# Batch-0 setup: the order of the query-weight fold, the token split and the logit/transpose operand on ScalarE, VectorE and TensorE

A Trainium2 kernel in raw Bass, reviewed for correctness before it was run.

## The reference

~~~python
import numpy as np
import jax
import jax.numpy as jnp
def _softmax(x, axis=-1):
    return jax.nn.softmax(x, axis=axis)
def _gelu(x):
    return jax.nn.gelu(x, approximate=True)
def _silu(x):
    return jax.nn.silu(x)
def _sigmoid(x):
    return jax.nn.sigmoid(x)
def _layernorm(x, axis=-1, eps=1e-05):
    m = jnp.mean(x, axis=axis, keepdims=True)
    v = jnp.var(x, axis=axis, keepdims=True)
    return (x - m) / jnp.sqrt(v + eps)
def _scatter_add(tgt, idx, src, axis=0):
    return tgt.at[idx].add(src)
def _segment_sum(src, seg, n):
    return jax.ops.segment_sum(src, seg, n)
kernel_name = 'mk_seq_postln_d1_jaxref_r8_bf8921'
def setup_inputs(seed: int=0):
    np.random.seed(seed)
    _w = jnp.asarray
    def _L0_attn_setup():
        import jax, jax.numpy as jnp
        import numpy as np
        DIM = 128
        HEADS = 16
        DIM_HEAD = 64
        key = jax.random.key(seed)
        ks = jax.random.split(key, 6)
        inner = HEADS * DIM_HEAD
        s = lambda fan_in: 1.0 / np.sqrt(fan_in)
        return {'x': jax.random.normal(ks[0], (4, 512, DIM), dtype=jnp.float32), 'W_qkv': jax.random.normal(ks[1], (DIM, inner * 3), dtype=jnp.float32) * s(DIM), 'W_f': jax.random.normal(ks[2], (DIM_HEAD, DIM_HEAD), dtype=jnp.float32) * s(DIM_HEAD), 'b_f': jax.random.normal(ks[3], (DIM_HEAD,), dtype=jnp.float32) * 0.01, 'W_out': jax.random.normal(ks[4], (inner, DIM), dtype=jnp.float32) * s(inner), 'b_out': jax.random.normal(ks[5], (DIM,), dtype=jnp.float32) * 0.01}
    _L0_attn_in = _L0_attn_setup()
    def _L0_ffn_setup():
        import jax, jax.numpy as jnp
        import numpy as np
        NUM_EXPERTS = 8
        TOP_K = 2
        key = jax.random.key(seed)
        ks = jax.random.split(key, 6)
        B, S, D, F = (2, 256, 128, 512)
        E = NUM_EXPERTS
        sd = 1.0 / np.sqrt(D)
        sf = 1.0 / np.sqrt(F)
        return {'x': jax.random.normal(ks[0], (B, S, D), dtype=jnp.float32), 'gate_w': jax.random.normal(ks[1], (E, D), dtype=jnp.float32) * sd, 'w1': jax.random.uniform(ks[2], (F, E, D), dtype=jnp.float32, minval=-sd, maxval=sd), 'b1': jax.random.uniform(ks[3], (E, F), dtype=jnp.float32, minval=-sd, maxval=sd), 'w2': jax.random.uniform(ks[4], (D, E, F), dtype=jnp.float32, minval=-sf, maxval=sf), 'b2': jax.random.uniform(ks[5], (E, D), dtype=jnp.float32, minval=-sf, maxval=sf)}
    _L0_ffn_in = _L0_ffn_setup()
    _d = {'L0_attn_x': _L0_attn_in['x'], 'L0_attn_W_qkv': _L0_attn_in['W_qkv'], 'L0_attn_W_f': _L0_attn_in['W_f'], 'L0_attn_b_f': _L0_attn_in['b_f'], 'L0_attn_W_out': _L0_attn_in['W_out'], 'L0_attn_b_out': _L0_attn_in['b_out'], 'L0_ffn_gate_w': _L0_ffn_in['gate_w'], 'L0_ffn_w1': _L0_ffn_in['w1'], 'L0_ffn_b1': _L0_ffn_in['b1'], 'L0_ffn_w2': _L0_ffn_in['w2'], 'L0_ffn_b2': _L0_ffn_in['b2']}
    _x0 = _d['L0_attn_x']
    _d['L0_attn_x'] = jax.random.normal(jax.random.fold_in(jax.random.key(seed), 1), (8, 512, 128), dtype=_x0.dtype)
    del _x0
    return _d
def reference(L0_attn_x, L0_attn_W_qkv, L0_attn_W_f, L0_attn_b_f, L0_attn_W_out, L0_attn_b_out, L0_ffn_gate_w, L0_ffn_w1, L0_ffn_b1, L0_ffn_w2, L0_ffn_b2):
    def _L0_attn_ref(x, W_qkv, W_f, b_f, W_out, b_out):
        import jax, jax.numpy as jnp
        import numpy as np
        DIM = 128
        HEADS = 16
        DIM_HEAD = 64
        B, N, C = x.shape
        H, D = (HEADS, DIM_HEAD)
        qkv = x @ W_qkv
        q, k, v = jnp.split(qkv, 3, axis=-1)
        reshape = lambda t: t.reshape(B, N, H, D).transpose(0, 2, 1, 3)
        q, k, v = (reshape(q), reshape(k), reshape(v))
        fmap = lambda t: jax.nn.relu(t @ W_f + b_f)
        q = fmap(q)
        k = fmap(k)
        kv = jnp.einsum('bhnd,bhne->bhde', k, v)
        out = jnp.einsum('bhnd,bhde->bhne', q, kv)
        k_sum = k.sum(axis=2)
        normalizer = jnp.einsum('bhnd,bhd->bhn', q, k_sum)
        out = out / (normalizer[..., None] + 1e-06)
        out = out.transpose(0, 2, 1, 3).reshape(B, N, H * D)
        return out @ W_out + b_out
    def _L0_ffn_ref(x, gate_w, w1, b1, w2, b2):
        import jax, jax.numpy as jnp
        import numpy as np
        NUM_EXPERTS = 8
        TOP_K = 2
        logits = jnp.einsum('bsd,ed->bse', x, gate_w)
        probs = jax.nn.softmax(logits, axis=-1)
        topk_probs, topk_idx = jax.lax.top_k(probs, TOP_K)
        oh = jax.nn.one_hot(topk_idx, NUM_EXPERTS, dtype=x.dtype)
        h = jnp.einsum('bsd,fed,bske->bskf', x, w1, oh)
        h = h + jnp.take(b1, topk_idx, axis=0)
        h = jax.nn.gelu(h)
        y = jnp.einsum('bskf,def,bske->bskd', h, w2, oh)
        y = y + jnp.take(b2, topk_idx, axis=0)
        out = jnp.sum(y * topk_probs[..., None], axis=-2)
        return out
    x = L0_attn_x
    x = _layernorm(x + _L0_attn_ref(x, L0_attn_W_qkv, L0_attn_W_f, L0_attn_b_f, L0_attn_W_out, L0_attn_b_out), axis=-1)
    x = _layernorm(x + _L0_ffn_ref(x, L0_ffn_gate_w, L0_ffn_w1, L0_ffn_b1, L0_ffn_w2, L0_ffn_b2), axis=-1)
    return x
_drawn_inputs = setup_inputs
def setup_inputs(seed=0):
    import zlib
    import numpy as np
    out = dict(_drawn_inputs(seed))
    spreads = {}
    factors = {'L0_attn_b_f': 8.0, 'L0_attn_b_out': 4.464, 'L0_ffn_b1': 7.025, 'L0_ffn_b2': 4.959}
    for name, (base, spread) in spreads.items():
        noise = np.random.default_rng([zlib.crc32(name.encode()), seed]).standard_normal(out[name].shape)
        drawn = base * np.exp(spread * noise) if base else spread * noise
        out[name] = jnp.asarray(drawn.astype(out[name].dtype))
    for name, factor in factors.items():
        out[name] = (out[name] * factor).astype(out[name].dtype)
    return out
~~~

## The kernel before

This version passed the check below.

Parts that the change does not touch are left out, as marked.

~~~python
from contextlib import ExitStack
import numpy as np
import concourse.bass as bass
from concourse import mybir
ALU = mybir.AluOpType
ACT = mybir.ActivationFunctionType
AX_X = mybir.AxisListType.X
F32 = mybir.dt.float32
F32R = mybir.dt.float32r
BF16 = mybir.dt.bfloat16
I32 = mybir.dt.int32
U32 = mybir.dt.uint32
ds = bass.ds
P = 128
D = 128
B, S = 8, 512
N = B * S
TILES = S // P
H, DH = 16, 64
HD = H * DH
CH = HD // P
E, F = 8, 512
FC = F // P
TOPK = 2
PIECES = TILES * TOPK
BLK = 256
NBLK = (N * TOPK + E * (BLK - 1)) // BLK
REGION = N + BLK
SAFE = 6
EARLY = -(-(SAFE * S * TOPK - E * (BLK - 1)) // BLK)
LATE = NBLK - EARLY
ERAS = (4, SAFE, B - 1, B)
def whole(batches):
    return (batches * S * TOPK + E * (BLK - 1)) // BLK
NEEDS = [max(EARLY + E, whole(4)) if g < 4 else whole(6) if g < 6 else whole(g + 1) for g in range(B)]
FETCH = {30: 0, 31: 1, 33: 2, 34: 3, 37: 4, 38: 5}
STAT_AT = {**{28 + q: (q,) for q in range(8)}, 37: (8,), 38: (9,), 39: (10,), 40: (11, 12, 13)}
CHAIN_AT = {36: (0, 4, 0), 37: (0, 4, 1), 40: (4, 7, None)}
NORM_AT = {38: 0}
PAIRED = 8
RELAYED = (3, *(2 for _ in range(1, B - 1)), CH)
COPIES = 8
HALVED = NBLK - 2
ROW = D + 4
XS_ROWS = E * REGION + BLK
NOWHERE = E * REGION
LN_EPS = 1e-5
NORM_EPS = 1e-6
RSQRT_SEED = float(0x5F3759DF)
SLOTS = 6
ROW_SLOTS = 10
KT_SLOTS = 4
W_ROW = 2 * F + FC + D
SPLIT_AT = {1: ((0, 2), (1, 5)), **{b: ((b, 3),) for b in range(2, B)}}
W_SLOTS = 8
_C = {}
_at = 0
for _name, _n in (("ident", P), ("tri", P), ("ones", P), ("mask", CH * 32), ("iota", E), ("dest", B * TILES * TOPK),
                  ("first", E), ("block", NBLK), ("step", 16), ("turn", len(ERAS) * E), ("take", 2), ("spread", HD)):
    _C[_name] = (_at, _at + _n)
    _at += _n
C_COLS = _at
QUAD = 32
def shape_constants():
# ... lines 65 to 69 left out
    p = np.arange(P)
    put("ident", np.eye(P))
    put("tri", p[:, None] < p[None, :])
    put("ones", np.ones((P, P)))
# ... lines 74 to 87 left out
def program(nc, x, xT, wqkvT, wf, bf, wout, bout, gwT, w12, consts, out):
    ctx = ExitStack()
    with ctx:
        def sb(name, shape, dt=F32):
            return ctx.enter_context(nc.sbuf_tensor(name, shape, dt))
        def pb(name, shape, dt=F32):
            return ctx.enter_context(nc.psum_tensor(name, shape, dt))
        def sem(name):
            return ctx.enter_context(nc.semaphore(name))
        wb = nc.dram_tensor("expert_weights", [E, P, W_ROW], F32, kind="Internal").ap()
        xs = nc.dram_tensor("expert_rows", [XS_ROWS, ROW], F32, kind="Internal").ap()
        rs = nc.dram_tensor("normalisers", [CH, 2, COPIES, S], F32, kind="Internal").ap()
        ys = nc.dram_tensor("expert_results", [TOPK * N, D], F32, kind="Internal").ap()
        cst = sb("cst", [P, _C["spread"][0]])
        def con(name, rows=P):
            lo, hi = _C[name]
            return cst[0:rows, lo:hi]
# ... lines 105 to 128 left out
        gw = sb("gw", [P, E])
        turn_gate = sb("turn_gate", [P, P + E])
        ones_b = sb("ones_b", [P, P], BF16)
        tri_b = sb("tri_b", [P, P], BF16)
# ... lines 133 to 213 left out
        def result_at(n, t):
            return psX2[bank_of(n)][:, 0:D] if n >= HALVED and t else psY2[bank_of(n)][:, t, :]
        def before(n):
            return n if n <= PAIRED else n - 1
        in_ident, in_bf, in_c, in_fold, in_x0, in_x, in_small = (
            sem(n) for n in ("in_ident", "in_bf", "in_c", "in_fold", "in_x0", "in_x", "in_small"))
        cleared, zero_ready, filled = (sem(n) for n in ("cleared", "zero_ready", "filled"))
        cast, fold_pe, fold_hi, fold_lo, mean_pe, gwc_ready = (
            sem(n) for n in ("cast", "fold_pe", "fold_hi", "fold_lo", "mean_pe", "gwc_ready"))
        xT_h, xT_l, x_h, x_l = (sem(n) for n in ("xT_h", "xT_l", "x_h", "x_l"))
        kT_pe, kT_done, kr_pe, k_h, k_l, q_pe, q_done, g_pe, g_done, m_pe, m_first, m_second = (
# ... lines 225 to 246 left out
        N_STEPS, LN_STEPS, ST_STEPS, ROUTE_STEPS = 3, 12, 2 * TILES, 23
        TOP_AT, HOT_AT = 11, 14
# ... lines 249 to 373 left out
        FEW = 2
# ... lines 375 to 385 left out
                    j, k = i // TOPK, i % TOPK
                    pool.indirect_dma_start(xs, bass.IndirectOffsetOnAxis(ap=pos_2[o % 2][:, j, k:k + 1], axis=0),
                                            rows_2[o % 2][:, j, k, :], None).then_inc(scattered_2[o % 2] if o < SAFE else scattered_last[o - SAFE], 16)
            def normalise(c, p):
                pool.wait_ge(bc_in[c], arrivals(c, p))
                if c >= 4:
                    pool.wait_ge(o_pe, CH * p + c - 3)
                pool.tensor_tensor(qn[:, c % 4, :], q_act[:, c, :], copies_at(c, p), ALU.mult).then_inc(qn_copied, 1)
            pool.wait_ge(xT_h, 1)
            low(xT_lo[:, :], xT_raw[:, 0:S], xT_hi[:, :]).then_inc(xT_l, 1)
            for b in range(B + 1):
                if b < B:
                    pool.wait_ge(x_h, b + 1)
                    low(x_lo[:, :, :], x_raw[:, b * TILES:(b + 1) * TILES, :], x_hi[:, :, :]).then_inc(x_l, 1)
                if b >= 2:
                    scatter(b - 2, range(FEW))
                if 1 <= b < B:
                    for c in range(RELAYED[b - 1], CH):
                        normalise(c, b - 1)
                if b >= 2:
                    if b == B:
                        pool.wait_ge(o_pe, CH * (b - 1) + 4)
                    scatter(b - 2, range(FEW, PIECES))
                if b + 1 < B:
                    pool.wait_ge(xT_h, b + 2)
                    low(xT_lo[:, :], xT_raw[:, (b + 1) * S:(b + 2) * S], xT_hi[:, :]).then_inc(xT_l, 1)
            def store(n):
                u, r = n % SLOTS, n % ROW_SLOTS
                for c in range(2):
                    pool.wait_ge((e_y1, e_y)[c], n + 1)
                    pool.indirect_dma_start(ys, bass.IndirectOffsetOnAxis(ap=xrow[r][:, c, D:D + 1].bitcast(I32), axis=0),
                                            yrow[u][:, c, :], None, bounds_check=TOPK * N - 1, oob_is_err=False).then_inc(e_out[r], 16)
            for n in range(NBLK):
                if 4 <= n < 4 + PIECES // 2:
                    scatter(B - 1, (2 * (n - 4), 2 * (n - 4) + 1))
                store(n)
            pool.wait_ge(f_last[1], 16)
            pool.tensor_tensor(pair[B - 1][:, 2:, 0, :], pair[B - 1][:, 2:, 0, :], pair[B - 1][:, 2:, 1, :], ALU.add).then_inc(f_pool, 1)
        @block.tensor
        def _(pe):
            mm = pe.matmul
            def three(outp, a_hi, a_lo, b_hi, b_lo, start=True, stop=True):
                mm(outp, a_hi, b_hi, start=start, stop=False)
                mm(outp, a_hi, b_lo, start=False, stop=False)
                return mm(outp, a_lo, b_hi, start=False, stop=stop)
            pe.wait_ge(zero_ready, 1)
            for _ in range(10):
                mm(psS[:, 0:P], zeros[:, 0, 0:P], zeros[:, 0, 0:P], start=True, stop=True)
            pe.wait_ge(in_fold, 48)
            for c in range(CH):
                last = mm(psA[:, 1, c * P:(c + 1) * P], wqkvT_sb[:, CH + c, :], wfd[:, :], start=True, stop=True)
                if c % 4 == 3:
                    last.then_inc(fold_pe, 1)
            def fold_queries():
                pe.wait_ge(in_fold_q, 16)
                for c in range(CH):
                    last = mm(psG[:, c // 4, c % 4 * P:(c % 4 + 1) * P], wqkvT_sb[:, c, :], wfd[:, :], start=True, stop=True)
                last.then_inc(fold_pe, 1)
            def gate_mean():
                pe.wait_ge(in_c, 16)
                pe.wait_ge(in_small, 32)
                mm(psS[:, 0:E], con("ones"), gw[:, :], start=True, stop=True).then_inc(mean_pe, 1)
            def fold_values():
                pe.wait_ge(in_fold_v, 48)
                pe.wait_ge(cast, 6)
                for cc in range(CH):
                    if cc == 2:
                        pe.wait_ge(gwc_ready, 2)
                    if cc == 4:
                        pe.wait_ge(fold_lo, 3)
                    last = mm((psO, psS, psG[:, 0, :], psG[:, 1, :])[cc // 2][:, cc % 2 * 256:(cc % 2 + 1) * 256],
                              wqkvT_sb[:, 2 * CH + cc, :], woutd[:, cc, :, :], start=True, stop=True)
                    if cc % 2:
                        last.then_inc(fold_pe, 1)
            def logits(p):
                pe.wait_ge(zT_done, p + 1)
                pe.wait_ge(route, ROUTE_STEPS * p)
                for j in range(TILES):
                    last = mm(z_at[j], zT[:, j * P:(j + 1) * P], turn_gate[:, :], start=True, stop=True)
                last.then_inc(z_pe, 1)
            def ranks(o):
                pe.wait_ge(route, ROUTE_STEPS * o + HOT_AT)
                pe.wait_ge(x1_done, TILES * (o + 1))
                mm(psS_c[:, :, :], tri_b[:, :], hot_sum[:, :, :], start=True, stop=False)
                for j in range(TILES):
                    last = mm(psS_c[:, j + 1:, :], ones_b[:, :], hot_sum[:, j:j + 1, :].broadcast_to([P, TILES - j, E]),
                              start=False, stop=j == TILES - 1)
                last.then_inc(c_pe, 1)
            def attention(b):
                cur, prev = b < B, 1 <= b <= B
                p = b - 1
                def keys(c):
                    if c == 0:
                        pe.wait_ge(xT_l, b + 1)
                    if c >= 2:
                        pe.wait_ge(kT_done, CH * b + c - 1)
                    if b == 0 and c % 4 == 0:
                        pe.wait_ge(fold_lo, 1 + c // 4)
                    at = slice(c * P, (c + 1) * P)
                    three(bankA[c % 2], wk_hi[:, at], wk_lo[:, at], xT_hi[:, :], xT_lo[:, :]).then_inc(kT_pe, 1)
                def turn_keys(c):
                    pe.wait_ge(kT_done, CH * b + c + 1)
                    if c == 0 and prev:
                        pe.wait_ge(m_first, b)
                    if c == 0 and b == 0:
                        pe.wait_ge(in_ident, 16)
                    if c == 1 and prev:
                        pe.wait_ge(m_second, b)
                    if c == 1 and b == 0:
                        pe.wait_ge(fold_lo, 2)
                    if c >= 2:
                        pe.wait_ge(k_l, CH * b + c - 1)
                    for t in range(TILES):
                        at = slice(t * P, (t + 1) * P)
                        last = pe.transpose(bankA[2 + c % 2][:, at], kT[:, (CH * b + c) % KT_SLOTS, at], con("ident"))
                    last.then_inc(kr_pe, 1)
                def spread_norm(c):
                    if c == 0:
                        pe.wait_ge(r_l, p + 1)
                        pe.wait_ge(spread_ready, 1)
                    if c < 2:
                        pe.wait_ge(g_done, 2 * (p + 1))
                    else:
                        pe.wait_ge(qn_done, spread_upto(p) + c - 1)
                    mm(psG[:, c % 2, :], spread[:, c, :], r_hl[:, :], start=True, stop=True).then_inc(bc_pe, 1)
                def output(c):
                    if c == 0:
                        pe.wait_ge(m_first, b)
                        pe.wait_ge(x1_done, TILES * p)
                    if c == CH // 2:
                        pe.wait_ge(m_second, b)
                    if cur and c >= RELAYED[p]:
                        pe.wait_ge(qn_copied, copied_upto(p) + c - RELAYED[p] + 1)
                    else:
                        pe.wait_ge(qn_done, spread_upto(p) + c + 1)
# ... lines 521 to 569 left out
                for c in range(CH):
                    if cur and c and c + 1 < CH:
                        keys(c + 1)
                    if prev and c + 1 < RELAYED[p]:
                        spread_norm(c + 1)
                    if cur:
                        turn_keys(c)
                    if b == 0 and c == 2:
                        fold_queries()
                    if b == 0 and c == 3:
                        gate_mean()
                    if b == B and c == CH - 1:
                        turn_rows(0)
                    if prev and c >= behind:
                        output(c - behind)
                if prev:
# ... lines 586 to 606 left out
            def turn_rows(n):
# ... lines 608 to 612 left out
                for c in range(2):
                    last = pe.transpose(psX2[bank_of(n)][:, c * P:(c + 1) * P], xrow[n % ROW_SLOTS][:, c, 0:D], con("ident"))
                last.then_inc(e_T, 1)
            def choose(n):
# ... lines 617 to 632 left out
            def second_layer(n, expert):
# ... lines 634 to 637 left out
                for t in range(2):
                    for c in range(FC):
                        last = mm(result_at(n, t), hT[v][:, c, t * P:(t + 1) * P], w2_all[:, ds(expert * (FC * D) + c * D, D)], start=c == 0, stop=c == FC - 1)
                    if n >= HALVED and t == 0:
                        last.then_inc(e_half, 1)
                last.then_inc(e_down, 1)
# ... lines 644 to 659 left out
        def _(act):
# ... lines 661 to 668 left out
            act.wait_ge(zero_ready, 1)
            act.activation(warm[:, 0:1], zeros[:, 0, 0:1], ACT.Copy).then_inc(warmed, 1)
            act.wait_ge(in_x0, 16)
            hi(xT_hi[:, :], xT_raw[:, 0:S]).then_inc(xT_h, 1)
            for i in range(2):
                act.wait_ge(fold_pe, i + 1)
                hi(wk_hi[:, i * 512:(i + 1) * 512], psA[:, 1, i * 512:(i + 1) * 512]).then_inc(fold_hi, 1)
            act.wait_ge(in_bf, 32)
            def exponents(o):
                act.wait_ge(route, ROUTE_STEPS * o + TOP_AT)
                act.activation(tope[:, :, :], topd[:, :, :], ACT.Exp).then_inc(exp_done, 1)
            def fill(o):
                if o >= 2:
                    act.wait_ge(scattered_2[o % 2], 16 * TILES * TOPK * (o // 2))
                act.wait_ge(x1_done, TILES * (o + 1))
                hi(rows_2[o % 2][:, :, :, 0:D], x1[:, o * TILES:(o + 1) * TILES, None, :].broadcast_to([P, TILES, TOPK, D]), scale=0.5).then_inc(filled_rows, 1)
            def first_norm(p):
                act.wait_ge(route, ROUTE_STEPS * p + 2)
                for j in range(TILES):
                    act.activation(x1[:, p * TILES + j, :], z_at[j][:, 0:D], ACT.Identity,
                                   bias=ln[:, 3, j:j + 1], scale=ln[:, 1, j:j + 1]).then_inc(x1_done, 1)
            def attention(b):
                cur, prev = b < B, 1 <= b <= B
                p = b - 1
                def key(c):
                    act.wait_ge(kT_pe, CH * b + c + 1)
                    n = CH * b + c
                    if n >= KT_SLOTS:
                        act.wait_ge(kr_pe, n - KT_SLOTS + 1)
                        act.wait_ge(ksum_done, (n - KT_SLOTS) // 2 + 1)
                    hi(kT[:, n % KT_SLOTS, :], bankA[c % 2], ACT.Relu, bias=bf_col[:, 0:1]).then_inc(kT_done, 1)
                def key_hi(c):
                    act.wait_ge(kr_pe, CH * b + c + 1)
                    if c == 0:
                        act.wait_ge(g_pe, 2 * b)
                    hi(k_hi[:, :, c * P:(c + 1) * P], bankA[2 + c % 2].rearrange("p (t d) -> p t d", d=P)).then_inc(k_h, 1)
                def query(c):
                    act.wait_ge(q_pe, CH * b + c + 1)
                    if b == 0 and c == 6:
                        act.wait_ge(spread_ready, 1)
                    if prev:
                        act.wait_ge(n_pe, b)
                        if c >= RELAYED[p]:
                            act.wait_ge(qn_copied, copied_upto(p) + c - RELAYED[p] + 1)
                        else:
                            act.wait_ge(qn_done, spread_upto(p) + c + 1)
                    hi(q_act[:, c, :], bankA[c % 4], ACT.Relu, bias=bf_col[:, 0:1]).then_inc(q_done, 1)
                def tokens_hi():
                    if b == 0:
                        act.wait_ge(in_xr0, 16)
                    act.wait_ge(g_pe, 2 * b)
                    hi(x_hi[:, :, :], x_raw[:, b * TILES:(b + 1) * TILES, :]).then_inc(x_h, 1)
                if cur:
                    key(0)
                    if b:
                        tokens_hi()
                for c in range(CH):
                    if cur and c + 1 < CH:
                        key(c + 1)
                    if cur:
                        key_hi(c)
                    for ex, at in SPLIT_AT.get(b, ()):
                        if c == at:
                            act.wait_ge(in_w1[ex % 2], 16 * (ex // 2 + 1))
                            if ex >= 2:
                                act.wait_ge(w1_out[ex % 2], 16 * (ex // 2))
                            hi(w1_split[ex % 2][:, 0:F], w1_raw[ex % 2]).then_inc(w1_h, 1)
                    if b == 0 and c == 4:
                        act.wait_ge(fold_pe, 3)
                        hi(wq_hi[:, :], psG[:, :, :].rearrange("p a s -> p (a s)")).then_inc(fold_hi, 1)
                    if b == 0 and c == 5:
                        tokens_hi()
                if cur:
                    for c in range(CH):
                        query(c)
                if cur:
                    if prev:
                        first_norm(p)
                    if b + 1 < B:
                        if b == 0:
                            act.wait_ge(in_x, 32)
                        act.wait_ge(q_pe, CH * (b + 1))
                        hi(xT_hi[:, :], xT_raw[:, (b + 1) * S:(b + 2) * S]).then_inc(xT_h, 1)
                    if prev:
                        exponents(p)
                    def gram_copy(h):
                        act.wait_ge(g_pe, 2 * b + h + 1)
                        if h == 0:
                            act.wait_ge(m_pe, 2 * b)
                        hi(gm[:, h * 512:(h + 1) * 512], psG[:, h, :]).then_inc(g_done, 1)
                    def norm_half(h):
                        half = slice(h * S // 2, (h + 1) * S // 2)
                        act.wait_ge(n_step, N_STEPS * b + 2 + h)
                        hi(r_hi[:, half], rn[:, 1, half]).then_inc(r_h, 1)
                        hi(r_rest[:, half], rn[:, 1, half], scale=con("take")[:, 1:2]).then_inc(r_h, 1)
                    gram_copy(0)
                    if prev:
                        fill(p)
                    act.wait_ge(r_l, b)
                    norm_half(0)
                    if b == B - 1:
                        norm_half(1)
                    gram_copy(1)
                    if b < B - 1:
                        norm_half(1)
                    act.wait_ge(m_pe, 2 * b + 1)
                    act.wait_ge(o_pe, CH * b)
                    hi(mixed[:, 0:CH // 2, :], bankA[2].rearrange("p (c d) -> p c d", d=D)).then_inc(m_first, 1)
            for b in range(B + 1):
                attention(b)
            act.activation(warm[:, 1:2], zeros[:, 0, 0:1], ACT.Gelu_apprx_tanh).then_inc(warmed, 1)
            def last_norm(g):
                act.wait_ge(f_ln, LN_STEPS * (1 if g < 4 else 2 if g < B - 1 else 3))
                some = TILES if g < B - 1 else 2
                for t in range(some):
                    i = g * TILES + t
                    act.activation(pair[g][:, t, 1, :], pair[g][:, t, 0, :], ACT.Identity,
                                   bias=ln[:, 3, i:i + 1], scale=ln[:, 1, i:i + 1]).then_inc(f_norm, 1)
                act.wait_ge(f_norm, TILES * g + some)
                act.dma_start(out_v[:, g * TILES:g * TILES + some, :], pair[g][:, 0:some, 1, :]).then_inc(f_out[g], 16)
            def gelu(n):
                v, u = n % 2, n % W_SLOTS
                act.wait_ge(e_w[u], 16 * (n // W_SLOTS) + 16)
                for c in range(FC):
                    act.wait_ge(e_up, FC * n + c // 2 * 2 + 2)
                    if c == 0 and n >= 2:
                        act.wait_ge(e_down, n - 1)
                    act.activation(hT[v][:, c, :], psH[v][:, c, :], ACT.Gelu_apprx_tanh,
                                   bias=w_raw[u][:, 2 * F + c:2 * F + c + 1]).then_inc(e_gelu, 1)
            for n in range(NBLK + 1):
                if n < NBLK:
                    act.wait_ge(e_T, n + 1)
                    if n >= 2:
                        act.wait_ge(e_up, FC * (n - 1))
                    v = n % 2
                    hi(xT_hi[:, v * BLK:(v + 1) * BLK], psX2[bank_of(n)], scale=2.0).then_inc(e_Th, 1)
                if n >= 1:
                    gelu(n - 1)
# ... lines 807 to 816 left out
        def _(dve):
# ... lines 818 to 844 left out
            for i in range(2):
                dve.wait_ge(fold_hi, i + 1)
                at_ = slice(i * 512, (i + 1) * 512)
                lo(wk_lo[:, at_], psA[:, 1, at_], wk_hi[:, at_]).then_inc(fold_lo, 1)
            first_ = con("first", 1)
            tb = Steps(dve, tab_step, 0)
            def remember(i):
# ... lines 852 to 875 left out
            def gone(cum, n, k):
                table_ = (past if n == EARLY else late_past)[0][:, 0:n * k].rearrange("p (n k) -> p n k", k=k)
                tb(dve.tensor_tensor(table_, cum[:, None, 16:16 + k].broadcast_to([1, n, k]),
                                     con("block", 1)[:, 0:n, None].broadcast_to([1, n, k]), ALU.is_le))
                tb.wait()
            def weighted(by, n, k):
# ... lines 882 to 888 left out
            def write_table(lo_, n):
                tb(dve.scalar_tensor_tensor(tab[:, 2, 0:n], con("block", 1)[:, 0:n], float(BLK), tab[:, 1, 0:n], ALU.mult, ALU.add))
                tb.wait()
                dve.tensor_copy(tabi[:, 0, lo_:lo_ + n], tab[:, 0, 0:n]).then_inc(table, 1)
                dve.tensor_scalar(tabi[:, 1, lo_:lo_ + n], tab[:, 2, 0:n], at_row[:, 0:1], float(NOWHERE), ALU.add, ALU.min).then_inc(table, 1)
            def early_table(part):
# ... lines 895 to 910 left out
                if part == 3:
                    weighted(con("turn", 1), EARLY, 2 * E)
                    summed(0, EARLY, 2 * E)
                if part == 4:
# ... lines 915 to 917 left out
            def late_table(part):
# ... lines 919 to 940 left out
                if part == 3:
                    weighted(con("turn", 1), LATE, n)
                if part == 4:
                    summed(0, LATE, n)
# ... lines 945 to 949 left out
            class Router:
# ... lines 951 to 961 left out
                def mark(self):
# ... lines 963 to 966 left out
                    step(dve.tensor_tensor(hot[:, :, :, :].rearrange("p t k e -> p (t k) e"),
                                           con("iota")[:, None, :].broadcast_to([P, TILES * TOPK, E]),
                                           topf[:, :, :].rearrange("p t k -> p (t k)")[:, :, None].broadcast_to([P, TILES * TOPK, E]),
                                           ALU.is_equal))
                    step.wait()
                    step(dve.tensor_tensor(hot_sum[:, 0:TILES, :], hot[:, :, 0, :], hot[:, :, 1, :], ALU.add))
                def weigh(self):
# ... lines 974 to 983 left out
                    step(dve.tensor_copy(rows_2[o % 2][:, :, :, D].bitcast(I32),
                                         con("dest")[:, o * TILES * TOPK:(o + 1) * TILES * TOPK].rearrange("p (t k) -> p t k", k=TOPK)))
                def place(self):
                    step, o = self.step, self.o
# ... lines 988 to 1004 left out
                wait_alone(dve, st.which, st.n)
                for j in range(TILES):
                    st(dve.bn_aggr(mv[:, j, :], stats[:, j, :]))
                st.wait()
            def scale_logits(p):
                norm_steps(Steps(dve, ln_step, LN_STEPS * p), slice(0, TILES))
                dve.wait_ge(ln_step, LN_STEPS * (p + 1))
                some = TILES - 1
                dve.tensor_tensor(logit[:, 0:some, :], psO_l, ln[:, 1, 0:some][:, :, None].broadcast_to([P, some, E]),
                                  ALU.mult).then_inc(route, 1)
                dve.tensor_tensor(logit[:, some, :], z_at[some][:, D:], ln[:, 1, some:TILES].broadcast_to([P, E]),
                                  ALU.mult).then_inc(route, 1)
            def rows_low(n):
                at = slice(n % 2 * BLK, (n % 2 + 1) * BLK)
                dve.wait_ge(e_Th, n + 1)
                dve.scalar_tensor_tensor(xT_lo[:, at], psX2[bank_of(n)], 2.0, xT_hi[:, at].bitcast(F32), ALU.mult, ALU.subtract).then_inc(e_Tl, 1)
            def attention(b):
                cur, prev = b < B, 1 <= b <= B
                p = b - 1
                router = routers[p] if cur and prev else None
                def normalise(c):
                    dve.wait_ge(bc_pe, spread_upto(p) + c + 1)
                    if c >= 4:
                        dve.wait_ge(o_pe, CH * p + c - 3)
                    dve.tensor_tensor(qn[:, c % 4, :], q_act[:, c, :], psG[:, c % 2, :], ALU.mult).then_inc(qn_done, 1)
                def key_lo(c):
                    dve.wait_ge(k_h, CH * b + c + 1)
                    at = slice(c * P, (c + 1) * P)
                    lo(k_lo[:, :, at], bankA[2 + c % 2].rearrange("p (t d) -> p t d", d=P), k_hi[:, :, at]).then_inc(k_l, 1)
                def column_sums(i):
                    n = CH * b + 2 * i
                    dve.wait_ge(kT_done, n + 2)
                    if i == 0:
                        dve.wait_ge(ks_done, b)
                    dve.tensor_reduce(ksum[:, 2 * i:2 * i + 2], kT[:, n % KT_SLOTS:n % KT_SLOTS + 2, :], AX_X, ALU.add).then_inc(ksum_done, 1)
                def mixed_second(b):
                    dve.wait_ge(m_pe, 2 * b + 2)
                    dve.wait_ge(o_pe, CH * b)
                    dve.tensor_copy(mixed[:, CH // 2:, :], bankA[3].rearrange("p (c d) -> p c d", d=D)).then_inc(m_second, 1)
                for c in range(CH):
                    if prev and (b == B or c < RELAYED[p]):
                        normalise(c)
                    if b == B and c == 2:
                        mixed_second(B - 1)
                    if b == B and c == 3:
                        routers[B - 2].weigh()
                    if b == B and c == 5:
                        routers[B - 2].place()
                    if cur and c:
                        key_lo(c - 1)
                    if cur and c % 2 and (c < CH // 2 or b == B - 1):
                        column_sums(c // 2)
                    if b == B - 1 and c % 2 == 0:
                        early_table(c // 2)
                    for ex, at in SPLIT_AT.get(b, ()):
                        if c == at + 1:
                            dve.wait_ge(w1_h, ex + 1)
                            lo(w1_split[ex % 2][:, F:], w1_raw[ex % 2], w1_split[ex % 2][:, 0:F]).then_inc(w1_l, 1)
                    if b == 0 and c == 4:
                        dve.wait_ge(in_c, 16)
                        dve.wait_ge(in_ident, 16)
                        dve.tensor_copy(ones_b[:, :], con("ones")).then_inc(cast, 1)
                        dve.tensor_copy(tri_b[:, :], con("tri")).then_inc(cast, 1)
                        dve.tensor_copy(base[:, :], con("first")).then_inc(cast, 1)
                    if b == 0 and c == 6:
                        dve.wait_ge(mean_pe, 1)
                        dve.wait_ge(in_small, 32)
                        dve.tensor_copy(turn_gate[:, 0:P], con("ident")).then_inc(gwc_ready, 1)
                        dve.scalar_tensor_tensor(turn_gate[:, P:], psS[:, 0:E], -1.0 / D, gw[:, :], ALU.mult, ALU.add).then_inc(gwc_ready, 1)
                        dve.wait_ge(fold_hi, 3)
                        lo(wq_lo[:, :], psG[:, :, :].rearrange("p a s -> p (a s)"), wq_hi[:, :]).then_inc(fold_lo, 1)
                if cur:
                    key_lo(CH - 1)
                if b == 0:
                    for i, src in enumerate((psO[:, :], psS[:, :], psG[:, 0, :], psG[:, 1, :])):
                        dve.wait_ge(fold_pe, 4 + i)
                        dve.tensor_copy(vo[:, i * 512:(i + 1) * 512], src).then_inc(fold_lo, 1)
                    dve.wait_ge(in_spread, 16)
                    dve.tensor_copy(spread[:, :, :], spread_raw[:, :, :]).then_inc(spread_ready, 1)
                if b == B:
                    rows_low(0)
                if prev:
                    dve.wait_ge(o_pe, CH * b)
                    dve.scalar_tensor_tensor(zT[:, :], psO[:, :], bout_col[:, 0:1], xT_raw[:, p * S:(p + 1) * S],
                                             ALU.add, ALU.add).then_inc(zT_done, 1)
                if b < B - 1:
                    for i in range(CH // 4, CH // 2):
                        column_sums(i)
                if cur:
                    dve.wait_ge(ksum_done, CH // 2 * (b + 1))
                    dve.wait_ge(n_pe, b)
                    dve.tensor_tensor(ksd[:, :, :], con("mask").rearrange("p (c h) -> p c h", h=QUAD),
                                      ksum[:, :, None].broadcast_to([P, CH, QUAD]), ALU.mult).then_inc(ks_done, 1)
                if b == B - 1:
                    early_table(4)
                if cur and prev:
                    means(p)
                    scale_logits(p)
                    router.pick()
                if cur:
                    dve.wait_ge(n_pe, b + 1)
                    ns = Steps(dve, n_step, N_STEPS * b)
                    ns(dve.tensor_scalar(rn[:, 0, :], psG[:, 1, :], NORM_EPS, None, ALU.add))
                    if prev:
                        router.mark()
                    ns.wait()
                    for h in range(2):
                        half = slice(h * S // 2, (h + 1) * S // 2)
                        ns(dve.reciprocal(rn[:, 1, half], rn[:, 0, half]))
                    if 1 <= b < B - 1:
                        router.weigh()
                        router.place()
                    dve.wait_ge(r_h, 4 * (b + 1))
                    dve.scalar_tensor_tensor(r_hl[:, :], r_hi[:, :].bitcast(F32), con("take")[:, 0:1], r_rest[:, :],
                                             ALU.mult, ALU.add).then_inc(r_l, 1)
                    if b < B - 1:
                        mixed_second(b)
            routers = [Router(o) for o in range(B)]
            for b in range(B + 1):
                attention(b)
            def result(n):
                u, r = n % SLOTS, n % ROW_SLOTS
                dve.wait_ge(e_down, n + 1)
                if n >= SLOTS:
                    dve.wait_ge(e_out[(n - SLOTS) % ROW_SLOTS], 32 * ((n - SLOTS) // ROW_SLOTS + 1))
                dve.tensor_tensor(yrow[u][:, :, :], psY2[bank_of(n)], b2_bc[n % W_SLOTS], ALU.add).then_inc(e_y0, 1)
                dve.wait_ge(e_y0, n + 1)
                for c in range(2):
                    dve.scalar_tensor_tensor(yrow[u][:, c, :], yrow[u][:, c, :], xrow[r][:, c, D + 1:D + 2], xrow[r][:, c, 0:D],
                                             ALU.mult, ALU.add).then_inc((e_y1, e_y)[c], 1)
            def last_result(n, c):
                k = 2 * (n - HALVED) + c
                u, r = n % SLOTS, n % ROW_SLOTS
                dve.wait_ge((e_half, e_down)[c], (n - HALVED + 1, n + 1)[c])
                dve.wait_ge(e_out[(n - SLOTS) % ROW_SLOTS], 32 * ((n - SLOTS) // ROW_SLOTS + 1))
                dve.tensor_tensor(yrow[u][:, c, :], result_at(n, c), b2_bc[n % W_SLOTS][:, c, :], ALU.add).then_inc(e_y0, 1)
                dve.wait_ge(e_y0, HALVED + k + 1)
                dve.scalar_tensor_tensor(yrow[u][:, c, :], yrow[u][:, c, :], xrow[r][:, c, D + 1:D + 2], xrow[r][:, c, 0:D],
                                         ALU.mult, ALU.add).then_inc((e_y1, e_y)[c], 1)
            def last_means(g, tiles, arrived):
                dve.wait_ge(arrived, 16)
                at = slice(tiles[0], tiles[-1] + 1)
                dve.tensor_tensor(pair[g][:, at, 0, :], pair[g][:, at, 0, :], pair[g][:, at, 1, :], ALU.add).then_inc(f_sum, 1)
                dve.wait_ge(f_sum, 2 * g + tiles[0] // 2 + 1)
                st = Steps(dve, f_stats, 2 * (g * TILES + tiles[0]))
# ... lines 1150 to 1206 left out
def kernel(L0_attn_x, L0_attn_W_qkv, L0_attn_W_f, L0_attn_b_f, L0_attn_W_out, L0_attn_b_out,
# ... lines 1208 to 1224 left out
    args = {n: nc.dram_tensor(n, a.shape, mybir.dt.from_np(a.dtype), kind="ExternalInput").ap() for n, a in arrays.items()}
    out = nc.dram_tensor("out", (B, S, D), F32, kind="ExternalOutput").ap()
# ... lines 1227 to 1230 left out
~~~

## The change

The change shortens the critical path of the first batch. ScalarE rounds the folded query weights one chunk earlier and splits the token rows at the last chunk, so the fold reaches VectorE sooner. VectorE postpones the identity half of `turn_gate`, which only the later `logits` matmuls read, until the folded values have been copied out of PSUM. TensorE's reuse of `psS` then waits only for the centred gate weights that read it.

~~~diff
--- before.py
+++ after.py
@@ -449,9 +449,9 @@
                 pe.wait_ge(in_fold_v, 48)
                 pe.wait_ge(cast, 6)
                 for cc in range(CH):
                     if cc == 2:
-                        pe.wait_ge(gwc_ready, 2)
+                        pe.wait_ge(gwc_ready, 1)
                     if cc == 4:
                         pe.wait_ge(fold_lo, 3)
                     last = mm((psO, psS, psG[:, 0, :], psG[:, 1, :])[cc // 2][:, cc % 2 * 256:(cc % 2 + 1) * 256],
                               wqkvT_sb[:, 2 * CH + cc, :], woutd[:, cc, :, :], start=True, stop=True)
@@ -732,12 +732,12 @@
                             act.wait_ge(in_w1[ex % 2], 16 * (ex // 2 + 1))
                             if ex >= 2:
                                 act.wait_ge(w1_out[ex % 2], 16 * (ex // 2))
                             hi(w1_split[ex % 2][:, 0:F], w1_raw[ex % 2]).then_inc(w1_h, 1)
-                    if b == 0 and c == 4:
+                    if b == 0 and c == 3:
                         act.wait_ge(fold_pe, 3)
                         hi(wq_hi[:, :], psG[:, :, :].rearrange("p a s -> p (a s)")).then_inc(fold_hi, 1)
-                    if b == 0 and c == 5:
+                    if b == 0 and c == CH - 1:
                         tokens_hi()
                 if cur:
                     for c in range(CH):
                         query(c)
@@ -1068,9 +1068,8 @@
                         dve.tensor_copy(base[:, :], con("first")).then_inc(cast, 1)
                     if b == 0 and c == 6:
                         dve.wait_ge(mean_pe, 1)
                         dve.wait_ge(in_small, 32)
-                        dve.tensor_copy(turn_gate[:, 0:P], con("ident")).then_inc(gwc_ready, 1)
                         dve.scalar_tensor_tensor(turn_gate[:, P:], psS[:, 0:E], -1.0 / D, gw[:, :], ALU.mult, ALU.add).then_inc(gwc_ready, 1)
                         dve.wait_ge(fold_hi, 3)
                         lo(wq_lo[:, :], psG[:, :, :].rearrange("p a s -> p (a s)"), wq_hi[:, :]).then_inc(fold_lo, 1)
                 if cur:
@@ -1078,8 +1077,9 @@
                 if b == 0:
                     for i, src in enumerate((psO[:, :], psS[:, :], psG[:, 0, :], psG[:, 1, :])):
                         dve.wait_ge(fold_pe, 4 + i)
                         dve.tensor_copy(vo[:, i * 512:(i + 1) * 512], src).then_inc(fold_lo, 1)
+                    dve.tensor_copy(turn_gate[:, 0:P], con("ident")).then_inc(gwc_ready, 1)
                     dve.wait_ge(in_spread, 16)
                     dve.tensor_copy(spread[:, :, :], spread_raw[:, :, :]).then_inc(spread_ready, 1)
                 if b == B:
                     rows_low(0)
~~~

## The check

The check is the build for the chip, then a run in the instruction-level simulator with its race detector on. The run must end, and the outputs must be finite and agree with the reference within bounds. The ways it can end:

A. it passes
B. a data race: two accesses to the same memory (SBUF, PSUM or DRAM) that nothing orders, a PSUM bank conflict among them
C. a semaphore race: a wait that different increments can meet, or an increment or clear that is not ordered with a wait and can change what the wait sees
D. deadlock or hang: instructions wait on each other for ever, whether the build finds the cycle, the simulator stops, or the run times out
E. NaN or inf turns up in an output or on the way
F. wrong values: finite, but they differ from the reference by more than the check allows
G. a read of memory that was never written or still holds another tile's data, or an access out of bounds
H. the build refuses the kernel: no space, an operand or instruction that the hardware rules do not allow, or a check of the builder such as low-precision accumulation
I. the chip stops the program with an error

## The review, before the run

**`turn_gate[:, 0:P]`: least trusted.** VectorE writes it after the `vo` copies, and TensorE reads it in `logits(p)`. Before the change, `pe.wait_ge(gwc_ready, 2)` in `fold_values` ordered the two explicitly. Now no visible wait asks for the second increment.

What remains is `pe.wait_ge(zT_done, p + 1)`. For p = 0 that increment comes from a VectorE instruction in `attention(1)`, many instructions after the copy. `pe.wait_ge(spread_ready, 1)` also covers an instruction right behind the copy.

VectorE's queue is strict FIFO, so completion of a later instruction implies the copy is done. The kernel already relies on this for TensorE, where only `last` carries the increment. The self-waits on VectorE, such as `dve.wait_ge(e_y0, n + 1)`, guard overlap inside one pipeline, which is a different matter. If the detector credits only the instruction that increments, this is a race.

**`gwc_ready` counts.** There are still two increments. The first is now the `scalar_tensor_tensor` that reads `psS[:, 0:E]`, which is exactly what must finish before `cc == 2` writes `psS`. The second follows the wait for `fold_pe` 7, which TensorE reaches only after passing its wait for 1. The copy therefore cannot satisfy that wait. Leaving the wait at 2 would have been a cycle; 1 is not.

**`psG` and `wq_hi` at c = 3.**
- TensorE issues `fold_queries()` after `turn_keys(2)`.
- ScalarE at c = 3 first runs `key(4)` and `key_hi(3)`, which need `kT_pe` 5 and `kr_pe` 4. TensorE issues both after `fold_queries`, so `act.wait_ge(fold_pe, 3)` adds no cycle.
- TensorE's `keys(4)` needs `kT_done` 3 and `fold_lo` 2, neither of which lies behind the new `wq_hi`.
- VectorE reads `psG` only after `dve.wait_ge(fold_hi, 3)`.
- TensorE rewrites `psG` at `cc == 4` only after `pe.wait_ge(fold_lo, 3)`.
- No two engines can meet on those banks. `gate_mean` meanwhile writes `psS`.

**Token split at c = 7.** `x_h` 1 comes later, and Pool waits for it before `x_lo`. Pool has already produced `xT_lo` for batch 0, which is what `keys(0)` needs.

No wait on `x_l` appears in the visible TensorE chunk loop or its `keys` and `turn_keys` helpers. One before the loop would have hung the previous version too. ScalarE reaches `tokens_hi()` after `key_hi(7)`, which needs `kr_pe` 8. `turn_keys(7)` needs `kT_done` 8 and `k_l` 6, and `key_lo(5)` precedes VectorE's c = 6 block. So nothing circles back to `x_h`. `act.wait_ge(g_pe, 2 * b)` is zero here, and `in_xr0` is a DMA wait.

**VectorE tail of batch 0.** The four `vo` copies wait for `fold_pe` 4 to 7, then come `turn_gate`, then `spread`. ScalarE's `query(6)` waits for `spread_ready`. The extra copy only delays that; it waits for no new semaphore.

**Checked and found safe.**
- `con("ident")` is loaded: VectorE waited for `in_ident` 16 at c = 4.
- The two parts of `turn_gate` are disjoint columns, and both are written before the first `logits`.
- `fold_hi` still reaches 3 and `fold_lo` still reaches 7, in the same order.
- Aliasing: `wq_hi` is still written after the `fold_pe` 3 wait, and `x_hi` is written later than before. An earlier `wq_hi` could matter only if it shares bytes with a buffer laid out in the omitted lines.
- Shapes, dtypes and arithmetic are unchanged, so numerics do not move.

Chances: A 75, B 16, C 2, D 4, E 0, F 1, G 1, H 1, I 0.

Forecast: A

## The result

The version passed the check. It also gave the right result on a Trainium2 chip.

## An earlier try

An earlier version of this change deadlocked:

~~~text
DeadlockException: Deadlock detected!
simulate(): machine quiescent with 56 timeline(s) still parked — deadlock:
  core 0 I-1609: parked on SemWait { wait: SyncWait { sync_type: semaphore, id: 116, ant_name: Some("xT_h"), wait_mode: sem_ge_imm, wait_value: Some(2), wait_reg: None }, receive_overhead_ns: 35 }
  core 0 I-1611: parked on DeviceAcquire { device: Engine { engine: Pool, component: WAIT_STAGE }, role: OTHER, parts: DeviceParts { mask: 65535, mode: 0 } }
  core 0 I-1613: parked on DeviceAcquire { device: Engine { engine: Pool, component: WAIT_STAGE }, role: OTHER, parts: DeviceParts { mask: 65535, mode: 0 } }
  core 0 I-1615: parked on DeviceAcquire { device: Engine { engine: Pool, component: WAIT_STAGE }, role: OTHER, parts: DeviceParts { mask: 65535, mode: 0 } }
  core 0 I-2389: parked on DeviceAcquire { device: Engine { engine: PE, component: WAIT_STAGE }, role: OTHER, parts: DeviceParts { mask: 65535, mode: 0 } }
  core 0 I-2389: parked on SemWait { wait: SyncWait { sync_type: semaphore, id: 115, ant_name: Some("gwc_ready"), wait_mode: sem_ge_imm, wait_value: Some(2), wait_reg: None }, receive_overhead_ns: 29 }
[cut]
~~~

From that version to this one:

~~~diff
--- before.py
+++ after.py
@@ -444,19 +444,19 @@
             def gate_mean():
                 pe.wait_ge(in_c, 16)
                 pe.wait_ge(in_small, 32)
                 mm(psS[:, 0:E], con("ones"), gw[:, :], start=True, stop=True).then_inc(mean_pe, 1)
             def fold_values():
                 pe.wait_ge(in_fold_v, 48)
                 pe.wait_ge(cast, 6)
                 for cc in range(CH):
                     if cc == 2:
-                        pe.wait_ge(gwc_ready, 2)
+                        pe.wait_ge(gwc_ready, 1)
                     if cc == 4:
                         pe.wait_ge(fold_lo, 3)
                     last = mm((psO, psS, psG[:, 0, :], psG[:, 1, :])[cc // 2][:, cc % 2 * 256:(cc % 2 + 1) * 256],
                               wqkvT_sb[:, 2 * CH + cc, :], woutd[:, cc, :, :], start=True, stop=True)
                     if cc % 2:
                         last.then_inc(fold_pe, 1)
             def logits(p):
                 pe.wait_ge(zT_done, p + 1)
                 pe.wait_ge(route, ROUTE_STEPS * p)
~~~

## Which parts matter

Each of these was run through the same check:

- the change without its part at lines 453 to 453 (from `pe.wait_ge(gwc_ready, 2)`) of the kernel before: deadlocked ("DeadlockException: Deadlock detected! / simulate(): machine quiescent with 56 timeline(s) still parked — deadlock: /   core 0 I-1609: parked on SemWait { wait: SyncWait { sync_type: semaphore, id: 116, ant_name: Some("xT_h"), wait_mode: sem_ge_imm, wait_value: Some(2), wait_reg: None }, receive_overhead_ns: 35 }")
- the change without its part at lines 1072 to 1072 (from `dve.tensor_copy(turn_gate[:, 0:P], con("ident")).then_inc(gwc_ready, 1`) of the kernel before: failed with a data race ("PsumBankConflict: PSUM bank conflict (core 0): PE WRITE(psS) and the earlier DVE READ(psS) both use PSUM bank 7, partitions 0-31, and nothing orders them: the earlier instruction is DVE instruction #26 and engine PE is only synchronized with DVE instructions through #25. Two engines may not access one 2048-byte PSUM bank within the same 32-partition quadrant at the same time, reads included and whether or not their bytes overlap (here partitions 0-127 on DVE and 0-127 on PE): the bank is one single-ported RAM per partition and the hardware does not arbit")
- the change without its part at lines 1082 to 1082 (from `dve.wait_ge(in_spread, 16)`) of the kernel before: read memory that it had not written, or went out of bounds ("RuntimeError: Attempt to read data for sbuf tensor turn_gate (id: 38) accessed memory that's partially uninitialized")

## Why

**The wait at `cc == 2`.** `fold_values` overwrites `psS` at `cc == 2` and `cc == 3`. Before that, VectorE must finish reading `psS[:, 0:E]` in the `scalar_tensor_tensor` that centres the gate weights. That instruction is now the first to raise `gwc_ready`, so `pe.wait_ge(gwc_ready, 1)` waits for exactly that read.

The identity copy can no longer satisfy the wait. It stands after the four `vo` copies, which wait for `fold_pe` 4 to 7. `fold_pe` reaches 3 from the two key folds and the query fold. It reaches 4 at `cc == 1` and 5 only at `cc == 3`, behind TensorE's own wait.

**Threshold left at 2.** The run with this part left out, and the earlier try, deadlocked.
- In TensorE's order, `pe.wait_ge(gwc_ready, 2)` at `cc == 2` stands before the increment of `fold_pe` to 5 at `cc == 3`.
- In VectorE's order, the second trip of `dve.wait_ge(fold_pe, 4 + i)`, which asks for 5, stands before the copy that raises `gwc_ready` to 2.
- Each engine waits for something behind the other's wait. The message prints TensorE parked on `gwc_ready` with `wait_value: Some(2)`. The cut text does not show VectorE, so its half comes from the code.
- The first line printed, a wait for `xT_h` 2, is downstream. ScalarE raises `xT_h` to 2 only after all its batch-0 `query` calls, and `query(6)` needs `spread_ready`, which VectorE raises behind its blocked loop.

**Old copy left in place, threshold at 1.** That run failed with a PSUM bank conflict. The early `tensor_copy` supplies increment 1 while the reader of `psS` supplies increment 2. TensorE can then write `psS` while VectorE still reads it. The message names bank 7, VectorE instruction #26 as the reader, and synchronisation only through #25.

**`turn_gate[:, 0:P]`.** TensorE reads it in `logits`, and no visible wait asks for `gwc_ready` 2 any more. The order comes from `pe.wait_ge(zT_done, p + 1)`: for p = 0, VectorE raises `zT_done` in `attention(1)`, after the copy in `attention(0)`. The wording "synchronized with DVE instructions through #25" shows that the detector here credits a wait for a VectorE compute instruction's increment with VectorE's compute instructions up to that one, and the complete version passed. Without the new copy the operand's identity half is never written, and that run stopped on `turn_gate` as "partially uninitialized".

**`wq_hi` one chunk earlier.** `fold_queries()` follows `turn_keys(2)` in TensorE's order. At c = 3 ScalarE has already asked for `key(4)` and `key_hi(3)`, whose producers TensorE issues after the fold. The wait for `fold_pe` 3 therefore adds no new dependency. VectorE reads `psG` in the `wq_lo` split only after `dve.wait_ge(fold_hi, 3)`, and TensorE rewrites it only after `pe.wait_ge(fold_lo, 3)`.

**`tokens_hi` at the last chunk.** It delays `x_h`, which Pool awaits before `x_lo`. Pool has produced the batch-0 `xT_lo` by then, so `keys(0)` is not held up. The wait for `xT_h` 2 in the deadlock is consistent with Pool having already passed `x_h` 1.

**Not settled.** Neither ScalarE move was run alone, so their separate safety rests on the code and on the complete pass. Whether the change saves time is not shown. Buffer aliasing in the omitted lines is covered only by the pass.

## On a chip

The version also gave the right result on a Trainium2 chip, so what remains open is other timings, since no count of chip runs is shown. The PSUM page of the Trainium skill says that the hardware does not arbitrate colliding accesses to one bank and quadrant, so the `psS` hand-over must rest on the `gwc_ready` wait rather than on luck. By the code, it does.

## The review in hindsight

The forecast was right, and the deciding step was the count: "Leaving the wait at 2 would have been a cycle; 1 is not." The runs confirm both halves. The review also saw why 1 is the correct number: the first increment now comes from the reader of `psS`. The run that kept the old copy shows that the number alone is not enough.

One doubt stayed conditional: "If the detector credits only the instruction that increments, this is a race." The review called this operand its least trusted point, and it gave B 16. The review's own argument, that VectorE runs in order and that `zT_done` for p = 0 is raised after the copy, was sufficient. The later message with "through #25" agrees with it.

The review treated the two edits on VectorE mostly as a reordering. It did not say that removing the early copy and adding the late one are each indispensable, which two of the partial runs show.

## What to carry to other kernels

When two instructions raise one semaphore and their order changes, work out again which event each wait value stands for: here a threshold of 2 deadlocked, and a threshold of 1 with the old copy still first raced on a PSUM bank. When a producer moves behind a loop of waits, list what that loop waits for and check that the consumer does not block before supplying it. When an explicit wait for a compute engine's write is dropped, check whether the reader still waits for an increment attached to a later engine instruction of the same in-order engine; the completions of DMAs issued from one engine are not ordered in this way.
